# A change to a kernel

A Trainium2 kernel in raw Bass. Each change is traced through the code before it is run; then its result is given, and at the end why.

## The inputs

From the reference program:

~~~python
kernel_name = 'mk_adaln_attn_ffn_d1_seqx_r4_9fc849'
~~~

The reference program's inputs, by name, type and shape:

~~~text
x: float32 [8, 512, 256]
itok_B_0_7: int32 [8]
L0_cond_weight: float32 [8, 256, 256]
L0_cond_bias: float32 [8, 256]
L0_attn_W_Q: float32 [256, 256]
L0_attn_W_K: float32 [256, 256]
L0_attn_W_V: float32 [256, 256]
L0_attn_W_o: float32 [256, 256]
L0_cond2_wi: float32 [1024, 256]
L0_cond2_wo: float32 [256, 1024]
L0_cond2_common_wi_a: float32 [16, 256]
L0_cond2_common_wi_b: float32 [1024, 16]
L0_cond2_common_wo_a: float32 [16, 1024]
L0_cond2_common_wo_b: float32 [256, 16]
L0_cond2_experts_wi_a: float32 [8, 16, 256]
L0_cond2_experts_wi_b: float32 [8, 1024, 16]
L0_cond2_experts_wo_a: float32 [8, 16, 1024]
L0_cond2_experts_wo_b: float32 [8, 256, 16]
L0_ffn_w1: float32 [8, 256, 512]
L0_ffn_b1: float32 [8, 512]
L0_ffn_w2: float32 [8, 512, 512]
L0_ffn_b2: float32 [8, 512]
L0_ffn_w3: float32 [8, 512, 256]
L0_ffn_b3: float32 [8, 256]
L0_ffn_gate_w: float32 [256, 8]
L0_ffn_gate_b: float32 [8]
~~~

## The kernel

This version passes the check below. Parts that the changes do not touch are left out, as marked.

~~~python
from contextlib import ExitStack
import concourse.bass as bass
from concourse import mybir
F32 = mybir.dt.float32
F32R = mybir.dt.float32r
BF16 = mybir.dt.bfloat16
I32 = mybir.dt.int32
U32 = mybir.dt.uint32
ALU = mybir.AluOpType
ACT = mybir.ActivationFunctionType
AX = mybir.AxisListType
P = 128
B, S, D = 8, 512, 256
KD = D // P
TB = S // P
HEADS, DH = 16, 16
STRIP = 64
HC = HEADS * STRIP // P
PART = 32
F = 1024
KF = F // P
R = 16
LORA = D + F + F + D
NE = 8
H = 512
KH = H // P
NT = B * TB
ROW = D + NE
AHEAD = 4
HIT_GROUP = NT // 4
TILES = (2 * B * S + NE * (P - 1)) // P
TW = TILES + TILES % 2
ROUTE_REST = 3072
BIG = 1.0e30
UNITS = TB * HEADS
PAIR = 2
T_LAG, PV_LAG = 1, 2
INV_LAG, RT_LAG, NORM_LAG = 1, 2, 3
STEPS = UNITS // PAIR + NORM_LAG
def units_at(step):
    def units(n):
        return range(PAIR * n, PAIR * n + PAIR) if 0 <= PAIR * n < UNITS else ()
    def tile(n):
        per = HEADS // PAIR
        return n // per if 0 <= n < UNITS // PAIR and n % per == per - 1 else None
    return (units(step), units(step - T_LAG), units(step - PV_LAG),
            tile(step - INV_LAG), tile(step - RT_LAG), tile(step - NORM_LAG))
HID_EARLY = 2
H_PIECES = 4
FILLERS = ([(("hid", j), k) for j in range(HID_EARLY, KF) for k in range(KD)] +
           [(("h", t), piece) for t in range(TB) for piece in range(H_PIECES)] +
           [(("x1", t2), 0) for t2 in range(TB // 2)] + [(("ht", k), 0) for k in range(KD)] +
           [(None, 0), (("gate", 0), 0), (("softmax", 0), 0)])
def filler_at(step):
    return FILLERS[step] if step < len(FILLERS) else (None, 0)
def opening(attends, feeds):
    strips = [[(w, g) for w in ("qs", "ks")] for g in range(HC)]
    qk = [("q", 0), ("k", 0), ("q", 1), ("k", 1)]
    order = [("cond", o) for o in range(KD)]
    for n in range(2 * KD):
        order += [("fold_i", n), qk[n]]
    dense = [("v", 0), ("v", 1), ("x1t", 0), ("x1t", 1)]
    for n in range(4):
        order += [dense[n], ("fold_o", n)] + strips[n]
    for j in range(HID_EARLY):
        order += [("hid", j)] + strips[4 + 2 * j] + strips[5 + 2 * j]
    ours = ("cond", "q", "k", "v", "qs", "ks")
    return [n for n in order if (attends if n[0] in ours else feeds)]
def psum_plan(attends, feeds):
    rings = {"linear": [0, 1, 2, 3], "score": [0, 1, 2], "filler": [3], "t": [4, 5]}
    if not attends:
        rings["filler"] = rings["linear"]
    turn = dict.fromkeys(rings, 0)
    uses = [0] * 8
    plan = {}
    def take(name, kind):
        bank = rings[kind][turn[kind] % len(rings[kind])]
        turn[kind] += 1
        plan[name] = (bank, uses[bank])
        uses[bank] += 1
    for name in opening(attends, feeds):
        take(name, "linear")
    for step in range(STEPS):
        ss, ts, pvs, _, rt, _ = units_at(step) if attends else ((), (), (), None, None, None)
        for s in ss:
            take(("s", s), "score")
        name, piece = filler_at(step)
        if feeds and name is not None and piece == 0 and name[0] != "softmax":
            take(name, "filler")
        for pv in pvs:
            if pv % HEADS == 0:
                bank = 6 + (pv // HEADS) % 2
                plan[("pv", pv // HEADS)] = (bank, uses[bank])
                uses[bank] += 1
        for t in ts:
            take(("t", t), "t")
        if rt is not None:
            take(("rt", rt), "t")
    return plan, uses
assert len(FILLERS) <= STEPS
class Round:
    first_plan, first_uses = psum_plan(True, False)
    full_plan, full_uses = psum_plan(True, True)
    last_plan, last_uses = psum_plan(False, True)
    def __init__(self, b):
        first = isinstance(b, int) and b == 0
        last = isinstance(b, int) and b == B
        self.opening = opening(not last, not first)
        self.n = b
        self.b = None if last else b
        self.p = None if first else b - 1
        self.plan = Round.first_plan if first else Round.last_plan if last else Round.full_plan
    def start(self, i, more=0):
        if isinstance(self.n, int) and self.n == 0:
            return more
        return self.n * Round.full_uses[i] + (Round.first_uses[i] - Round.full_uses[i] + more)
    @staticmethod
    def total(i):
        return Round.first_uses[i] + (B - 1) * Round.full_uses[i] + Round.last_uses[i]
def build_kernel(nc, xT, x_cond_w, x_cond_b, itok, wq, wk, wv, wo, wi_t, wo_t, lora_c, lora_e,
                 gate_w, gate_b, w1, w2, w3, b1, b2, b3, ident, maskd, tri, sel, iota_r, iota_t,
                 tok, thr, out):
    hrows = nc.dram_tensor("hrows", [B * S, ROW], F32, kind="Internal").ap()
    out_rows = out.rearrange("b s d -> (b s) d")
    outer = ExitStack()
    part_a = ExitStack()
    with outer:
        def sb(name, shape, dt, ctx=outer):
            return ctx.enter_context(nc.sbuf_tensor(name, shape, dt))
        def sem(name):
            return outer.enter_context(nc.semaphore(name))
        bank = [outer.enter_context(nc.psum_tensor(f"bank{i}", [P, 512], F32)) for i in range(8)]
        id_f = sb("id_f", [P, P], F32)
        id_b = sb("id_b", [P, P], BF16)
        mask_b = sb("mask_b", [P, P], BF16)
        mask_f = sb("mask_f", [P, P], F32)
        itok_sb = sb("itok_sb", [1, B], I32)
        gb_sb = sb("gb_sb", [P, NE], F32)
        logits = sb("logits", [P, NT, NE], F32)
        tri_f = sb("tri_f", [P, P], F32)
        iota_r_sb = sb("iota_r_sb", [P, P], F32)
        iota_t_sb = sb("iota_t_sb", [P, TW], F32)
        tok_sb = sb("tok_sb", [P, NT], F32)
        thr_sb = sb("thr_sb", [P, 2 * NT + NE], F32)
        attn = ExitStack()
        with attn:
            q_sb = sb("q_sb", [P, HC, S], F32R, attn)
            k_sb = sb("k_sb", [P, HC, S], F32R, attn)
            v_sb = sb("v_sb", [P, TB, HEADS // 2, 2, 2, DH], F32, attn)
            probs = sb("probs", [P, 4, S], F32, attn)
            probs_t = sb("probs_t", [P, 4, S], F32, attn)
# ... lines 152 to 162 left out
        nmax = sb("nmax", [P, 8], F32, part_a)
        rsum = sb("rsum", [P, 2, HEADS], F32, part_a)
        rinv = sb("rinv", [P, HEADS], F32, part_a)
        rrep = sb("rrep", [P, D], F32, part_a)
        rt_sb = sb("rt_sb", [P, D], F32, part_a)
        ot_sb = sb("ot_sb", [P, KD, S], F32, part_a)
        x_high = sb("x_high", [P, KD, S], F32R, part_a)
        x_low = sb("x_low", [P, KD, S], F32R, part_a)
# ... lines 171 to 221 left out
        xgt = sb("xgt", [P, KD, P], F32)
        gid = sb("gid", [P, 1], U32)
        sid = sb("sid", [P, 1], U32)
        wsel = sb("wsel", [P, TILES], F32)
        z1 = sb("z1", [P, H], F32)
        z2 = sb("z2", [P, H], F32)
        g1 = sb("g1", [P, H], F32)
        g2 = sb("g2", [P, H], F32)
        g1t = sb("g1t", [P, KH, P], F32)
        g2t = sb("g2t", [P, KH, P], F32)
        y0 = sb("y0", [P, D], F32)
        y_sb = sb("y_sb", [P, D], F32)
        behind_route = sb("behind_route", [P, ROUTE_REST], F32)
        w1_sb = sb("w1_sb", [P, NE, KD, H], F32)
        w3_sb = sb("w3_sb", [P, NE, KH, D], F32)
        b1_sb = sb("b1_sb", [P, NE, H], F32)
        b2_sb = sb("b2_sb", [P, NE, H], F32)
        b3_sb = sb("b3_sb", [P, NE, D], F32)
        full = [sem(f"bank{i}_filled") for i in range(8)]
        free = [sem(f"bank{i}_drained") for i in range(8)]
        s_itok = sem("s_itok")
        s_const = sem("s_const")
        s_mid = sem("s_mid")
        s_x_high = sem("s_x_high")
        s_x_low = sem("s_x_low")
        s_eff = sem("s_eff")
        s_eff_high = sem("s_eff_high")
        s_hid_high = sem("s_hid_high")
        s_in = sem("s_in")
        s_xres = sem("s_xres")
        s_lora = sem("s_lora")
        s_x1out = sem("s_x1out")
        s_hout = sem("s_hout")
        s_prep = sem("s_prep")
        s_idb = sem("s_idb")
        s_hi = sem("s_hi")
        s_max = sem("s_max")
        s_chain = sem("s_chain")
# ... lines 260 to 288 left out
        N_CONST, N_MID, N_RC = 6, 7, 5
        BX, BT1, BT2, BL1, BL2, BL3 = 0, 1, 2, 3, 4, 5
        block = outer.enter_context(nc.Block())
        def filled(eng, name, rd):
            i, k = rd.plan[name]
            eng.wait_ge(full[i], rd.start(i, k + 1))
        def drained(eng, name, rd):
            i, k = rd.plan[name]
            eng.wait_ge(free[i], rd.start(i, k + 2))
        def vacant(eng, name, rd, after=()):
            least = {rd.plan[name][0]: rd.plan[name][1] + 1}
            for other in after:
                i, k = rd.plan[other]
                least[i] = max(least.get(i, 0), k + 2)
            for i, v in least.items():
                eng.wait_ge(free[i], rd.start(i, v))
        def at(name, rd):
            return bank[rd.plan[name][0]]
        def done(ins, name, rd):
            ins.then_inc(full[rd.plan[name][0]], 1)
        def taken(ins, name, rd):
            ins.then_inc(free[rd.plan[name][0]], 1)
        FOLDS = 2 * KD + KF // 2
        def fold_index(n):
            return n[1] + (2 * KD if n[0] == "fold_o" else 0)
        def on_act(t):
            return t % 4 == 3
        before_b = [Round.total(i) for i in range(8)]
        PRE_BANK, ID_BANK = 0, 1
        b_uses = [1, 1, 0, 0, 0, 0, 0, 0]
        before_c = [before_b[i] + b_uses[i] for i in range(8)]
        @block.sync
        def _(sp):
            sp.dma_start(itok_sb[:, :], itok).then_inc(s_itok, 16)
            sp.dma_start(wq_raw[:, :, :], wq).then_inc(s_const, 16)
            sp.wait_ge(s_itok, 16)
            def expert_of(b):
                return sp.value_load(itok_sb[0:1, bass.ds(b, 1)], min_val=0, max_val=NE - 1)
            def load_in(b, e):
                sp.dma_start(x_in[:, :, :], xT[bass.ds(b, 1), :, :, :].rearrange("o p k t -> (o p) k t")
                             ).then_inc(s_in, 16)
                sp.dma_start(wc_sb[:, :, :], x_cond_w[bass.ds(e, 1), :, :, :].rearrange("o p k t -> (o p) k t")
                             ).then_inc(s_in, 16)
                sp.dma_start(bc_sb[:, :], x_cond_b[bass.ds(e, 1), :, :].rearrange("o p k -> (o p) k")
                             ).then_inc(s_in, 16)
            def load_lora(e):
                for r, c in ((R, 0), (3 * R, D + F)):
                    sp.dma_start(lora[r:r + R, :], lora_e[bass.ds(e, 1), :, c:c + D + F].rearrange("o r n -> (o r) n")
                                 ).then_inc(s_lora, 16)
            def load_res(b):
                sp.dma_start(x_res[:, :, :], xT[bass.ds(b, 1), :, :, :].rearrange("o p k t -> (o p) k t")
                             ).then_inc(s_xres, 16)
            def value(rd, name, more):
                i, k = rd.plan[name]
                v = rd.start(i, k + more)
                return v if isinstance(v, int) else sp.snap(v)
            def wait_for(rd, sems, names, values):
                for name, v in zip(names, values):
                    sp.wait_ge(sems[rd.plan[name][0]], v)
                    sp.sem_inc(s_tick, 1)
            conds = [("cond", o) for o in range(KD)]
# ... lines 350 to 352 left out
            def turn(rd, last=False):
                if rd.b is not None:
                    if not last:
                        b1_ = rd.b + 1 if isinstance(rd.b, int) else sp.snap(rd.b + 1)
                        e_next = expert_of(b1_)
                        v_read = value(rd, conds[-1], 1)
                        v_cond = [value(rd, n, 2) for n in conds]
                    if rd.p is not None:
                        e = expert_of(rd.b)
                if rd.p is not None:
                    p = rd.p if isinstance(rd.p, int) else sp.snap(rd.p)
                    v_hdone = rd.p + 1 if isinstance(rd.p, int) else rd.b
                    v_x1t = [value(rd, n, 2) for n in x1ts]
                    v_fold = [value(rd, n, 1) for n in folds]
                    v_x1 = [value(rd, n, 2) for n in x1s]
                if rd.b is not None and not last:
                    wait_for(rd, full, conds[-1:], [v_read])
                    wait_for(rd, free, conds, v_cond)
                    load_in(b1_, e_next)
                if rd.p is not None:
                    if rd.b is not None:
                        wait_for(rd, free, x1ts, v_x1t)
                        load_res(rd.b)
                        wait_for(rd, full, folds, v_fold)
                        load_lora(e)
                    wait_for(rd, free, x1s, v_x1)
                    sp.dma_start(out[bass.ds(p, 1), :, :].rearrange("o (t p) d -> p (o t) d", p=P),
                                 x1_sb[:, :, :]).then_inc(s_x1out, 16)
                    sp.wait_ge(s_hdone, v_hdone)
                    sp.sem_inc(s_tick, 1)
                    sp.dma_start(hrows[bass.ds(p * S, S), :].rearrange("(t p) d -> p t d", p=P),
                                 h_sb[:, :, :]).then_inc(s_hout, 16)
# ... lines 385 to 391 left out
            sp.dma_start(wo_sb[:, :, :], wo).then_inc(s_mid, 16)
            sp.dma_start(lora[0:R, :], lora_c[:, 0:D + F]).then_inc(s_mid, 16)
            sp.dma_start(lora[2 * R:3 * R, :], lora_c[:, D + F:LORA]).then_inc(s_mid, 16)
            load_lora(e0)
            load_res(0)
            sp.dma_start(wi_base[:, :, :], wi_t).then_inc(s_mid, 16)
            sp.dma_start(wf_base[:, :, :], wo_t).then_inc(s_mid, 16)
            sp.dma_start(gw_sb[:, :, :], gate_w).then_inc(s_mid, 16)
            sp.dma_start(gb_sb[:, :], gate_b.partition_broadcast(P)).then_inc(s_mid, 16)
            turn(Round(0))
            with sp.Fori(1, B - 1) as b:
                turn(Round(b))
            turn(Round(B - 1), last=True)
            sp.dma_start(tri_f[:, :], tri).then_inc(s_rconst, 16)
            sp.dma_start(iota_r_sb[:, :], iota_r).then_inc(s_rconst, 16)
            sp.dma_start(iota_t_sb[:, :], iota_t).then_inc(s_rconst, 16)
            sp.dma_start(tok_sb[:, :], tok).then_inc(s_rconst, 16)
            sp.dma_start(thr_sb[:, :], thr).then_inc(s_rconst, 16)
            for i in range(8):
                sp.wait_ge(full[i], Round(B).start(i))
                sp.wait_ge(free[i], Round(B).start(i) + 1)
            for e in range(NE):
                sp.dma_start(w2_sb[:, e, :, :], w2[e]).then_inc(s_w2, 16)
            turn(Round(B))
            sp.wait_ge(s_x1out, 16 * B + 1)
            sp.wait_ge(s_hout, 16 * B + 1)
            for i in range(8):
                sp.wait_ge(full[i], before_b[i])
                sp.wait_ge(free[i], before_b[i] + 1)
            for e in range(NE):
                sp.dma_start(w1_sb[:, e, :, :], w1[e]).then_inc(s_w1, 16)
            sp.dma_start(b1_sb[:, :, :].rearrange("p e d -> p (e d)"), b1.partition_broadcast(P)).then_inc(s_bias, 16)
            sp.dma_start(b2_sb[:, :, :].rearrange("p e d -> p (e d)"), b2.partition_broadcast(P)).then_inc(s_bias, 16)
            sp.dma_start(b3_sb[:, :, :].rearrange("p e d -> p (e d)"), b3.partition_broadcast(P)).then_inc(s_bias, 16)
            for e in range(NE):
                sp.dma_start(w3_sb[:, e, :, :], w3[e]).then_inc(s_w3, 16)
            sp.wait_ge(s_add, 16 * TILES)
        @block.tensor
        def _(pe):
            for i in range(8):
                pe.sem_inc(free[i], 1)
            def mm(*a, **k):
                return nc.tensor.matmul(*a, **k)
            def product(rd, n, piece=None):
                what, m = n
                if what == "softmax":
                    return
                b, p = rd.b, rd.p
                def dst():
                    return at(n, rd)
                if what == "cond":
                    if m == 0:
                        pe.wait_ge(s_in, b * 48 + 48)
                    vacant(pe, n, rd)
                    for k in range(KD):
                        ins = mm(dst()[:, :], wc_sb[:, k, m * P:(m + 1) * P], x_in[:, k, :],
                                 start=(k == 0), stop=(k == KD - 1))
                elif what in ("q", "k"):
# ... lines 450 to 465 left out
                    for u in range(2):
                        ins = mm(dst()[:, :], sel_sb[r:r + PART, slot + u, :], parts[r:r + PART, c, slot + u, :],
                                 start=(u == 0), stop=(u == 1))
                elif what == "fold_i":
                    if m == 0:
                        pe.wait_ge(s_lora, p * 32 + 32)
                    k, fh = m // 2, m % 2
                    vacant(pe, n, rd)
                    ins = mm(dst()[:, :], lora[0:2 * R, k * P:(k + 1) * P], lora[0:2 * R, D + fh * 512:D + (fh + 1) * 512],
                             start=True, stop=True)
                elif what == "fold_o":
                    vacant(pe, n, rd)
                    for u in range(2):
                        j = 2 * m + u
                        ins = mm(dst()[:, u * D:(u + 1) * D], lora[2 * R:4 * R, j * P:(j + 1) * P],
                                 lora[2 * R:4 * R, F:F + D], start=True, stop=True)
                elif what == "x1t":
                    if m == 0:
                        for i in (6, 7):
                            pe.wait_ge(free[i], rd.start(i, 1))
                    vacant(pe, n, rd)
                    for k in range(KD):
                        ins = mm(dst()[:, :], wo_sb[:, k, m * P:(m + 1) * P], ot_sb[:, k, :],
                                 start=(k == 0), stop=(k == KD - 1))
                elif what == "hid":
                    if piece in (None, 0):
                        vacant(pe, n, rd, ([("fold_i", n4) for n4 in range(2 * KD)] +
                                           [("x1t", o) for o in range(KD)]) if m == 0 else ())
                    if m == 0:
                        pe.wait_ge(s_x_low, p * KD + KD)
                    for k in range(KD) if piece is None else (piece,):
                        cols = slice(m * P, (m + 1) * P)
                        for w, x in ((wi_high, x_high), (wi_high, x_low), (wi_low, x_high)):
                            ins = mm(dst()[:, :], w[:, k, cols], x[:, k, :], start=(k == 0 and w is wi_high and x is x_high),
                                     stop=(k == KD - 1 and w is wi_low))
                    if piece not in (None, KD - 1):
                        return
                elif what == "h":
# ... lines 504 to 534 left out
            def turn(rd):
                b, p = rd.b, rd.p
                for n in rd.opening:
                    product(rd, n)
                values = [("v", t2) for t2 in range(TB // 2)] + [(w, g) for g in range(HC) for w in ("qs", "ks")]
                for step in range(STEPS):
                    n_fill, piece = filler_at(step) if p is not None else (None, 0)
                    if b is None:
                        if n_fill is not None:
                            product(rd, n_fill, piece)
                        continue
                    ss, ts, pvs, _, rt, _ = units_at(step)
                    for s in ss:
                        w = (s // HEADS + 1) * P
                        vacant(pe, ("s", s), rd, values if s == 0 else ())
                        mm(at(("s", s), rd)[:, w - P:w], id_b[:, :], mask_b[:, :], start=True, stop=False,
                           skip_group_check=True)
                    for s in ss:
                        i, h = divmod(s, HEADS)
                        g, r = h // 2, STRIP * (h % 2)
                        n = ("s", s)
                        w = (i + 1) * P
                        done(mm(at(n, rd)[:, 0:w], q_sb[r:r + STRIP, g, i * P:(i + 1) * P],
                                k_sb[r:r + STRIP, g, 0:w], start=False, stop=True,
                                skip_group_check=True), n, rd)
                    if n_fill is not None:
                        product(rd, n_fill, piece)
                    for pv in pvs:
                        i, h = divmod(pv, HEADS)
                        n = ("pv", i)
                        if h == 0:
                            vacant(pe, n, rd, [("t", pv)])
                        else:
                            drained(pe, ("t", pv), rd)
                        r, col = PART * (h % 8 // 2), P * (h // 8)
                        for kb in range(i + 1):
                            ins = mm(at(n, rd)[r:r + PART, col:col + P],
                                     v_sb[:, kb, h // 2, h % 2, :, :].rearrange("p a d -> p (a d)"),
                                     probs_t[:, pv % 4, kb * P:(kb + 1) * P],
                                     start=(h % 2 == 0 and kb == 0), stop=(h % 2 == 1 and kb == i))
                        if h == HEADS - 1:
                            done(ins, n, rd)
                    for t in ts:
                        n = ("t", t)
                        vacant(pe, n, rd, [("s", t)])
                        for kb in range(t // HEADS + 1):
                            ins = nc.tensor.transpose(at(n, rd)[:, kb * P:(kb + 1) * P],
                                                      probs[:, t % 4, kb * P:(kb + 1) * P], id_f[:, :])
                        done(ins, n, rd)
                    if rt is not None:
                        n = ("rt", rt)
                        pe.wait_ge(s_rrep, b * TB + (rt + 1))
                        vacant(pe, n, rd)
                        for k in range(KD):
                            ins = nc.tensor.transpose(at(n, rd)[:, k * P:(k + 1) * P],
                                                      rrep[:, k * P:(k + 1) * P], id_f[:, :])
                        done(ins, n, rd)
# ... lines 592 to 601 left out
            pe.wait_ge(s_rconst, 16 * N_RC)
            pe.wait_ge(free[PRE_BANK], before_b[PRE_BANK] + 1)
            mm(bank[PRE_BANK][:, 0:NT * NE], tri_sb[:, :], hots[:, :, :].rearrange("p t e -> p (t e)"),
               start=True, stop=False, skip_group_check=True)
            for t in range(NT):
                later = NT - t
                ins = mm(bank[PRE_BANK][:, (t + 1) * NE:(NT + 1) * NE].rearrange("p (t e) -> p t e", e=NE),
                         ones_b[:, :], hots[:, t, :].unsqueeze(1).to_broadcast([P, later, NE]),
                         start=False, stop=(t == NT - 1), skip_group_check=True)
            ins.then_inc(full[PRE_BANK], 1)
            pe.wait_ge(free[ID_BANK], before_b[ID_BANK] + 1)
            for n in range(2 * NT // HIT_GROUP):
                pe.wait_ge(s_hit_r, n + 1)
# ... lines 615 to 622 left out
            def experts(j):
                pe.load(e_regs, etab[0:1, bass.ds(max(j, 0), 1) if isinstance(j, int) else bass.ds(j, 1), :]
                         .rearrange("p o d -> p (o d)"))
                e = [pe.snap(reg, min_val=0, max_val=NE - 1) for reg in e_regs]
                return [None] * -j + e if isinstance(j, int) and j < 0 else e
            def up(i, j):
                return before_c[i] + 1 + j
            def x_trans(j):
                pe.wait_ge(s_xg, 16 * j + 16)
                pe.wait_ge(free[BX], up(BX, j))
                for k in range(KD):
                    ins = nc.tensor.transpose(bank[BX][:, k * P:(k + 1) * P], xg[:, k * P:(k + 1) * P], id_f[:, :])
                ins.then_inc(full[BX], 1)
            def layer1(j, e):
                pe.wait_ge(free[BX], up(BX, j) + 1)
                for k in range(KD):
                    ins = mm(bank[BL1][:, :], xgt[:, k, :],
                             w1_sb[:, bass.ds(e, 1), k, :].rearrange("p o n -> p (o n)"),
                             start=(k == 0), stop=(k == KD - 1))
                ins.then_inc(full[BL1], 1)
            def g_trans(j, g, s_g, bt):
                pe.wait_ge(s_g, j + 1)
                pe.wait_ge(free[bt], up(bt, j))
                for k in range(KH):
                    ins = nc.tensor.transpose(bank[bt][:, k * P:(k + 1) * P], g[:, k * P:(k + 1) * P], id_f[:, :])
                ins.then_inc(full[bt], 1)
            def layer2(j, e, half):
                if half == 0:
                    pe.wait_ge(free[BT1], up(BT1, j) + 1)
                for k in range(2 * half, 2 * half + 2):
                    ins = mm(bank[BL2][:, :], g1t[:, k, :],
                             w2_sb[:, bass.ds(e, 1), k, :].rearrange("p o n -> p (o n)"),
                             start=(k == 0), stop=(k == KH - 1))
                if half == 1:
                    ins.then_inc(full[BL2], 1)
            def layer3(j, e):
                pe.wait_ge(free[BT2], up(BT2, j) + 1)
                pe.wait_ge(free[BL3], up(BL3, j))
                for k in range(KH):
                    ins = mm(bank[BL3][:, 0:D], g2t[:, k, :],
                             w3_sb[:, bass.ds(e, 1), k, :].rearrange("p o n -> p (o n)"),
                             start=(k == 0), stop=(k == KH - 1))
                ins.then_inc(full[BL3], 1)
            def step(j, has):
                e = experts(j)
# ... lines 668 to 691 left out
        def _(act):
# ... lines 693 to 697 left out
            act.sem_inc(s_x1out, 1)
            def take(rd, n, piece=None):
                what, m = n
                b, p = rd.b, rd.p
                if what == "cond":
                    if m == 0:
                        act.wait_ge(s_in, b * 48 + 48)
                    filled(act, n, rd)
                    ins = nc.scalar.activation(cond[:, m, :], at(n, rd)[:, :], ACT.Identity, bias=bc_sb[:, m:m + 1])
                elif what in ("q", "k"):
                    filled(act, n, rd)
                    nc.scalar.copy(parts[:, m, 0 if what == "q" else 2, :], at(n, rd)[:, :]).then_inc(s_hi, 1)
                    return
                elif what == "v":
                    filled(act, n, rd)
                    v_ps = at(n, rd)[:, :].rearrange("p (t s e d) -> p t s e d", t=2, e=2, d=DH)
                    nc.scalar.copy(v_sb[:, 2 * m:2 * m + 2, :, 0, 0, :], v_ps[:, :, :, 0, :])
                    ins = nc.scalar.copy(v_sb[:, 2 * m:2 * m + 2, :, 1, 1, :], v_ps[:, :, :, 1, :])
                elif what == "qs":
                    filled(act, n, rd)
                    ins = nc.scalar.copy(q_sb[:, m, :], at(n, rd)[:, :])
                elif what == "x1t":
                    drained(act, n, rd)
                    nc.scalar.copy(x_high[:, m, :], x1t[:, m, :]).then_inc(s_x_high, 1)
                    return
                elif what in ("fold_i", "fold_o"):
                    act.wait_ge(s_eff, p * FOLDS + (fold_index(n) + 1))
                    if what == "fold_i":
                        dst = wi_high[:, m // 2, m % 2 * 512:(m % 2 + 1) * 512]
                    else:
                        dst = wf_high[:, 2 * m:2 * m + 2, :].rearrange("p j d -> p (j d)")
                    nc.scalar.copy(dst, at(n, rd)[:, :]).then_inc(s_eff_high, 1)
                    return
                elif what == "hid" and piece in (None, KD - 1):
                    filled(act, n, rd)
                    nc.scalar.activation(hid_high[:, m, :], at(n, rd)[:, :], ACT.Relu).then_inc(s_hid_high, 1)
                    return
                elif what == "ht" and m == 1:
                    filled(act, n, rd)
                    ins = nc.scalar.copy(ht_sb[:, 1, :], at(n, rd)[:, :])
                elif what == "gate":
                    act.wait_ge(s_gneg, p + 1)
                    nc.scalar.activation(gexp[:, :, :], gexp[:, :, :], ACT.Exp).then_inc(s_gexp, 1)
                    return
                elif what == "x1":
                    if m == 0:
                        act.wait_ge(s_x1out, p * 16 + 1)
                    filled(act, n, rd)
                    ins = nc.scalar.copy(x1_sb[:, 2 * m:2 * m + 2, :].rearrange("p t d -> p (t d)"), at(n, rd)[:, :])
                else:
                    return
                taken(ins, n, rd)
            def turn(rd):
                b, p = rd.b, rd.p
                for n in rd.opening:
                    take(rd, n)
                for step in range(STEPS):
                    n_fill, piece = filler_at(step) if p is not None else (None, 0)
                    if b is None:
                        if n_fill is not None:
                            take(rd, n_fill, piece)
                        continue
                    ss, ts, _, _, rt, _ = units_at(step)
                    for s in ss:
                        i, h = divmod(s, HEADS)
                        n = ("s", s)
                        act.wait_ge(s_max, b * UNITS + (s + 1))
                        if h == 0 and i >= 2:
                            act.wait_ge(s_rrep, b * TB + (i - 1))
                        taken(nc.scalar.activation(probs[:, s % 4, 0:(i + 1) * P], at(n, rd)[:, 0:(i + 1) * P], ACT.Exp,
                                                   bias=nmax[:, s % 8:s % 8 + 1], accum_out=rsum[:, i % 2, h:h + 1]),
                              n, rd)
                    if n_fill is not None:
                        take(rd, n_fill, piece)
                    for t in ts:
                        if on_act(t):
                            n = ("t", t)
                            w = (t // HEADS + 1) * P
                            filled(act, n, rd)
                            taken(nc.scalar.copy(probs_t[:, t % 4, 0:w], at(n, rd)[:, 0:w]), n, rd)
                    if rt is not None:
                        n = ("rt", rt)
                        filled(act, n, rd)
                        if rt > 0:
                            drained(act, ("pv", rt - 1), rd)
                        taken(nc.scalar.copy(rt_sb[:, :], at(n, rd)[:, 0:D]), n, rd)
# ... lines 784 to 787 left out
            def gelu(j, z, g, s_z, s_g):
                act.wait_ge(s_z, j + 1)
                nc.scalar.activation(g[:, :], z[:, :], ACT.Gelu).then_inc(s_g, 1)
            def step(j, has):
                if has(2):
                    gelu(j + 2, z1, g1, s_z1, s_g1)
                if has(1):
                    gelu(j + 1, z2, g2, s_z2, s_g2)
# ... lines 796 to 802 left out
        def _(dve):
            V = nc.vector
            dve.wait_ge(s_const, 16 * N_CONST)
            V.tensor_scalar(wq_raw[:, :, :].rearrange("p k n -> p (k n)"), wq_raw[:, :, :].rearrange("p k n -> p (k n)"),
                            DH ** -0.5, None, ALU.mult).then_inc(s_prep, 1)
            dve.sem_inc(s_hout, 1)
            def low_part(rd, n):
# ... lines 810 to 815 left out
                elif what in ("fold_i", "fold_o"):
# ... lines 817 to 822 left out
                    taken(V.scalar_tensor_tensor(low, high.bitcast(F32), -1.0, at(n, rd)[:, :], ALU.mult, ALU.add),
                          n, rd)
            def take(rd, n, piece=None):
                what, m = n
                b, p = rd.b, rd.p
                if what in ("q", "k"):
                    slot = 0 if what == "q" else 2
                    dve.wait_ge(s_hi, b * (2 * KD) + (2 * m + slot // 2 + 1))
                    filled(dve, n, rd)
                    ins = V.scalar_tensor_tensor(parts[:, m, slot + 1, :], parts[:, m, slot, :].bitcast(F32), -1.0,
                                                 at(n, rd)[:, :], ALU.mult, ALU.add)
                elif what == "ks":
                    filled(dve, n, rd)
                    ins = V.tensor_copy(k_sb[:, m, :], at(n, rd)[:, :])
                elif what in ("fold_i", "fold_o"):
                    filled(dve, n, rd)
                    if what == "fold_i":
                        base = wi_base[:, m // 2, m % 2 * 512:(m % 2 + 1) * 512]
                    else:
                        base = wf_base[:, 2 * m:2 * m + 2, :].rearrange("p j d -> p (j d)")
                    V.scalar_tensor_tensor(at(n, rd)[:, :], at(n, rd)[:, :], 2.0, base, ALU.mult, ALU.add
                                           ).then_inc(s_eff, 1)
                    return
                elif what == "x1t":
                    if m == 0:
                        dve.wait_ge(s_xres, p * 16 + 16)
                    filled(dve, n, rd)
                    ins = V.tensor_tensor(x1t[:, m, :], at(n, rd)[:, :], x_res[:, m, :], ALU.add)
                elif what == "hid" and piece in (None, KD - 1):
                    dve.wait_ge(s_hid_high, p * KF + (m + 1))
                    ins = V.scalar_tensor_tensor(hid_low[:, m, :], at(n, rd)[:, :], 0.0,
                                                 hid_high[:, m, :].bitcast(F32), ALU.max, ALU.subtract)
                elif what == "h" and piece == H_PIECES - 1:
                    if m == 0:
                        dve.wait_ge(s_hout, p * 16 + 1)
                    filled(dve, n, rd)
                    ins = V.tensor_copy(h_sb[:, m, 0:D], at(n, rd)[:, 0:D])
                elif what == "ht" and m == 0:
                    filled(dve, n, rd)
                    ins = V.tensor_copy(ht_sb[:, 0, :], at(n, rd)[:, :])
                elif what == "gate":
                    filled(dve, n, rd)
                    taken(V.tensor_tensor(glog[:, :, :], at(n, rd)[:, 0:TB * NE].rearrange("p (t e) -> p t e", e=NE),
                                          gb_sb[:, :].unsqueeze(1).to_broadcast([P, TB, NE]), ALU.add), n, rd)
                    drained(dve, n, rd)
                    V.tensor_copy(logits[:, bass.ds(p * TB, TB), :], glog[:, :, :])
                    V.tensor_reduce(gmax[:, :], glog[:, :, :], AX.X, ALU.max).then_inc(s_gchain, 1)
# ... lines 870 to 873 left out
                elif what == "softmax":
# ... lines 875 to 879 left out
                    V.tensor_tensor(h_sb[:, :, D:ROW], gexp[:, :, :], ginv[:, :].unsqueeze(2).to_broadcast([P, TB, NE]),
                                    ALU.mult).then_inc(s_hdone, 1)
                    return
                else:
                    return
                taken(ins, n, rd)
            def turn(rd):
                b, p = rd.b, rd.p
                for before, n in zip([None] + rd.opening, rd.opening + [None]):
                    if n is not None:
                        take(rd, n)
                    if before is not None:
                        low_part(rd, before)
                for step in range(STEPS):
                    n_fill, piece = filler_at(step) if p is not None else (None, 0)
                    if b is None:
                        if n_fill is not None:
                            take(rd, n_fill, piece)
                        continue
                    ss, ts, _, inv, _, norm = units_at(step)
                    for s in ss:
                        n = ("s", s)
                        filled(dve, n, rd)
                        V.tensor_reduce(nmax[:, s % 8:s % 8 + 1], at(n, rd)[:, 0:(s // HEADS + 1) * P], AX.X, ALU.max,
                                        negate=True).then_inc(s_max, 1)
                    for t in ts:
                        if not on_act(t):
                            n = ("t", t)
                            w = (t // HEADS + 1) * P
                            filled(dve, n, rd)
                            taken(V.tensor_copy(probs_t[:, t % 4, 0:w], at(n, rd)[:, 0:w]), n, rd)
                    if n_fill is not None:
                        take(rd, n_fill, piece)
                    if inv is not None:
                        drained(dve, ("s", inv * HEADS + HEADS - 1), rd)
                        V.reciprocal(rinv[:, :], rsum[:, inv % 2, :]).then_inc(s_chain, 1)
                        dve.wait_ge(s_chain, b * TB + (inv + 1))
                        V.tensor_copy(rrep[:, :].rearrange("p (h d) -> p h d", d=DH),
                                      rinv[:, :].unsqueeze(2).to_broadcast([P, HEADS, DH])).then_inc(s_rrep, 1)
                    if norm is not None:
                        n = ("pv", norm)
                        drained(dve, ("rt", norm), rd)
                        filled(dve, n, rd)
                        taken(V.tensor_tensor(ot_sb[:, :, norm * P:(norm + 1) * P],
                                              at(n, rd)[:, 0:D].rearrange("p (k t) -> p k t", k=KD),
                                              rt_sb[:, :].rearrange("p (k t) -> p k t", k=KD), ALU.mult), n, rd)
            turn(Round(0))
            dve.wait_ge(s_mid, 16 * N_MID)
            with dve.Fori(1, B) as b:
                turn(Round(b))
            turn(Round(B))
            links = [0]
            def link(ins):
                links[0] += 1
                ins.then_inc(s_rchain, 1)
                dve.wait_ge(s_rchain, links[0])
            def over_e(ap):
                return ap.unsqueeze(2).to_broadcast([P, NT, NE])
            for i in range(8):
                dve.wait_ge(full[i], before_b[i])
                dve.wait_ge(free[i], before_b[i] + 1)
            dve.wait_ge(s_rconst, 16 * N_RC)
            link(V.memset(ones_b[:, :], 1.0))
            link(V.tensor_copy(tri_sb[:, :], tri_f[:, :]))
            link(V.memset(etab[:, :, :], 0))
            link(V.memset(tbase[:, :], 0.0))
            for c in range(2):
                src = logits if c == 0 else lg2
                link(V.tensor_reduce(m1[:, :], src[:, :, :], AX.X, ALU.max))
                link(V.tensor_tensor(rk[:, :, :], src[:, :, :], over_e(m1[:, :]), ALU.is_equal))
                link(V.tensor_tensor(rk[:, :, :], rk[:, :, :],
                                     thr_sb[:, 2 * NT:2 * NT + NE].unsqueeze(1).to_broadcast([P, NT, NE]), ALU.mult))
                link(V.tensor_reduce(m1[:, :], rk[:, :, :], AX.X, ALU.max))
                link(V.tensor_tensor(hot[c][:, :, :], rk[:, :, :], over_e(m1[:, :]), ALU.is_equal))
                if c == 0:
                    link(V.scalar_tensor_tensor(lg2[:, :, :].rearrange("p t e -> p (t e)"),
                                                hot[0][:, :, :].rearrange("p t e -> p (t e)"), -BIG,
                                                logits[:, :, :].rearrange("p t e -> p (t e)"), ALU.mult, ALU.add))
            V.tensor_tensor(hots[:, :, :], hot[0][:, :, :], hot[1][:, :, :], ALU.add).then_inc(s_ohot, 1)
            dve.wait_ge(full[PRE_BANK], before_b[PRE_BANK] + 1)
            link(V.tensor_tensor(cmpt[:, :, :],
                                 bank[PRE_BANK][:, NT * NE:(NT + 1) * NE].unsqueeze(2).to_broadcast([P, NE, 2 * NT]),
                                 thr_sb[:, 0:2 * NT].unsqueeze(1).to_broadcast([P, NE, 2 * NT]), ALU.is_gt))
            link(V.tensor_reduce(ntile[:, :], cmpt[:, :, :], AX.X, ALU.add))
            for e in range(NE):
                link(V.tensor_tensor(tbase[:, e + 1:e + 2], tbase[:, e:e + 1], ntile[:, e:e + 1], ALU.add))
            V.scalar_tensor_tensor(pre[:, :, :], tbase[:, 0:NE].unsqueeze(1).to_broadcast([P, NT, NE]), float(P),
                                   bank[PRE_BANK][:, 0:NT * NE].rearrange("p (t e) -> p t e", e=NE),
                                   ALU.mult, ALU.add).then_inc(free[PRE_BANK], 1)
            dve.wait_ge(free[PRE_BANK], before_b[PRE_BANK] + 2)
            for c in range(2):
                link(V.tensor_tensor(rk[:, :, :], hot[c][:, :, :], pre[:, :, :], ALU.mult))
                link(V.tensor_reduce(slot[:, :], rk[:, :, :], AX.X, ALU.add))
                link(V.tensor_copy(s_i[:, 0, :], slot[:, :]))
                link(V.tensor_scalar(s_i[:, 1, :], s_i[:, 0, :], 7, None, ALU.arith_shift_right))
                link(V.tensor_copy(s_j[:, c, :], s_i[:, 1, :]))
                link(V.scalar_tensor_tensor(s_r[:, c, :], s_j[:, c, :], -float(P), slot[:, :], ALU.mult, ALU.add))
            for n in range(2 * NT // HIT_GROUP):
                c, t0 = divmod(n * HIT_GROUP, NT)
# ... lines 979 to 983 left out
                for t in range(HIT_GROUP):
                    ins = V.tensor_scalar(hit_v[:, n % 2, t, :], iota_t_sb[:, :], s_j[:, c, t0 + t:t0 + t + 1],
                                          tok_sb[:, t0 + t:t0 + t + 1], ALU.is_equal, ALU.mult)
                ins.then_inc(s_hit_v, 1)
            link(V.tensor_tensor(starts[:, :, :], iota_t_sb[0:1, 0:TILES].unsqueeze(2).to_broadcast([1, TILES, NE - 1]),
# ... lines 989 to 992 left out
            dve.wait_ge(s_hitu, 2 * NT // HIT_GROUP)
            V.tensor_copy(ids_g[:, :], bank[ID_BANK][:, 0:TILES]).then_inc(free[ID_BANK], 1)
            dve.wait_ge(free[ID_BANK], before_b[ID_BANK] + 2)
            link(V.tensor_scalar(ids_f[:, :], ids_g[:, :], -1.0, 0.0, ALU.add, ALU.max))
            link(V.tensor_copy(gather_id[:, :], ids_f[:, :]))
            link(V.tensor_scalar(ids_f[:, :], ids_g[:, :], 0.0, float(2 * B * S), ALU.is_equal, ALU.mult))
            link(V.scalar_tensor_tensor(ids_f[:, :], ids_g[:, :], -1.0, ids_f[:, :], ALU.add, ALU.add))
            V.tensor_copy(scatter_id[:, :], ids_f[:, :]).then_inc(s_route, 1)
# ... lines 1001 to 1003 left out
            def experts(j):
                dve.load(e_regs, etab[0:1, bass.ds(max(j, 0), 1) if isinstance(j, int) else bass.ds(j, 1), :]
                         .rearrange("p o d -> p (o d)"))
                e = [dve.snap(reg, min_val=0, max_val=NE - 1) for reg in e_regs]
                return [None] * -j + e if isinstance(j, int) and j < 0 else e
            def up(i, j):
                return before_c[i] + 1 + j
            def fl(i, j):
                return before_b[i] + (1 if i == PRE_BANK else 0) + 1 + j
            def x_evac(j, e):
                dve.wait_ge(s_xg, 16 * j + 16)
                V.tensor_copy(wsel[:, bass.ds(j, 1)], xg[:, bass.ds(e + D, 1)]).then_inc(s_wsel, 1)
                dve.wait_ge(full[BX], fl(BX, j))
                V.tensor_copy(xgt[:, :, :].rearrange("p k t -> p (k t)"), bank[BX][:, 0:D]).then_inc(free[BX], 1)
            def add_bias(j, e, bl, z, bias, s_z):
                dve.wait_ge(full[bl], fl(bl, j))
                V.tensor_tensor(z[:, :], bank[bl][:, :], bias[:, bass.ds(e, 1), :].rearrange("p o n -> p (o n)"),
                                ALU.add).then_inc(s_z, 1)
            def t_evac(j, bt, gt):
                dve.wait_ge(full[bt], fl(bt, j))
                V.tensor_copy(gt[:, :, :].rearrange("p k t -> p (k t)"), bank[bt][:, :]).then_inc(free[bt], 1)
            def first(d):
                return True
            def step(j, has):
# ... lines 1028 to 1030 left out
                if has(0):
                    t_evac(j, BT2, g2t)
                    dve.wait_ge(full[BL3], fl(BL3, j))
                    V.tensor_tensor(y0[:, :], bank[BL3][:, 0:D], b3_sb[:, bass.ds(e[0], 1), :].rearrange("p o n -> p (o n)"),
                                    ALU.add).then_inc(free[BL3], 1)
                    dve.wait_ge(free[BL3], up(BL3, j) + 1)
                    if has is not first:
                        dve.wait_ge(s_add, 16 * j)
                    V.tensor_scalar(y_sb[:, :], y0[:, :], wsel[:, bass.ds(j, 1)], None, ALU.mult).then_inc(s_y, 1)
                if has(3):
                    x_evac(j + 3, e[3])
# ... lines 1042 to 1053 left out
        def _(pool):
            nc.gpsimd.memset(v_sb[:, :, :, :, :, :].rearrange("p t s e a d -> p (t s e a d)"), 0.0).then_inc(s_vzero, 1)
            pool.wait_ge(s_route, 1)
            pool.wait_ge(s_hout, 16 * B + 1)
            pool.wait_ge(s_x1out, 16 * B + 1)
            def gather(j, vj1):
                nc.gpsimd.tensor_copy(gid[:, :], gather_id[:, bass.ds(j, 1)]).then_inc(s_gid, 1)
                pool.wait_ge(s_gid, vj1)
                pool.sem_inc(s_tick, 1)
                nc.gpsimd.indirect_dma_start(
                    xg[:, :], None, hrows, bass.IndirectOffsetOnAxis(ap=gid[:, 0:1], axis=0),
                    bounds_check=B * S - 1, oob_is_err=False).then_inc(s_xg, 16)
            def scatter(j, vj1):
                nc.gpsimd.tensor_copy(sid[:, :], scatter_id[:, bass.ds(j, 1)]).then_inc(s_sid, 1)
                pool.wait_ge(s_sid, vj1)
                pool.wait_ge(s_y, vj1)
                pool.sem_inc(s_tick, 1)
                nc.gpsimd.indirect_dma_start(
                    out_rows, bass.IndirectOffsetOnAxis(ap=sid[:, 0:1], axis=0), y_sb[:, :], None,
                    bounds_check=B * S - 1, oob_is_err=False, compute_op=ALU.add).then_inc(s_add, 16)
            def xg_free(v_bank, v_sel):
                pool.wait_ge(full[BX], v_bank)
                pool.sem_inc(s_tick, 1)
                pool.wait_ge(s_wsel, v_sel)
                pool.sem_inc(s_tick, 1)
            filled_x = before_b[BX] + b_uses[BX]
            gather(0, 1)
            for j in range(3):
                xg_free(filled_x + j + 1, j + 1)
                gather(j + 1, j + 2)
            scatter(0, 1)
            xg_free(filled_x + 4, 4)
            gather(4, 5)
            with pool.Fori(1, TILES - 4) as j:
                v_added, v_j1, v_j4, v_j5 = (pool.snap(v) for v in (16 * j, j + 1, j + 4, j + 5))
                v_bx = pool.snap(j + (filled_x + 4))
                pool.wait_ge(s_add, v_added)
                scatter(j, v_j1)
                xg_free(v_bx, v_j4)
                gather(v_j4, v_j5)
            for j in range(TILES - 4, TILES):
                pool.wait_ge(s_add, 16 * j)
                scatter(j, j + 1)
_OUTS = [((B, S, D), "float32")]
def kernel(**inputs):
# ... lines 1099 to 1102 left out
    def chunked(w):
        n, k, m = w.shape
        return w.reshape(n, k // P, P, m).transpose(0, 2, 1, 3)
    def get(name):
        return _np.asarray(inputs[name])
    def lora_rows(wi_a, wi_b, wo_a, wo_b):
        return _np.concatenate([wi_a, wi_b.swapaxes(-1, -2), wo_a, wo_b.swapaxes(-1, -2)], axis=-1)
    iota = _np.arange(P, dtype=_np.float32)
    data = {
# ... lines 1112 to 1134 left out
        "sel": _np.stack([_np.tile(_np.kron(_np.eye(2), _np.kron(rows, _np.eye(DH))), (P // PART, 1))
                          for rows in ([[1, 0, 1, 0]], [[0, 1, 0, 1]], [[1, 1, 0, 0]], [[0, 0, 1, 1]])],
                         axis=1).astype(_np.float32),
        "iota_r": _np.tile(iota, (P, 1)),
        "iota_t": _np.tile(_np.arange(TW, dtype=_np.float32), (P, 1)),
        "tok": (_np.arange(NT)[None, :] * P + _np.arange(P)[:, None] + 1).astype(_np.float32),
        "thr": _np.tile(_np.concatenate([_np.arange(2 * NT) * P, NE - _np.arange(NE)]).astype(_np.float32), (P, 1)),
# ... lines 1142 to 1144 left out
    for name, a in data.items():
        a = _np.ascontiguousarray(a)
        arrays[f"in_{name}"] = a
        args.append(nc.dram_tensor(f"in_{name}", a.shape, _mybir.dt.from_np(a.dtype), kind="ExternalInput").ap())
    for i, (shape, dtype) in enumerate(_OUTS):
        dt = _mybir.dt.from_np(_np.dtype(dtype))
        args.append(nc.dram_tensor(f"out_{i}", shape, dt, kind="ExternalOutput").ap())
# ... lines 1152 to 1155 left out
~~~

## The check

Each version is built for the chip and then run in the instruction-level simulator with its race detector on. The run must end, and the outputs must be finite and agree with the reference within bounds. A version can fail by a data race, a semaphore race, a deadlock, NaN or inf, wrong values, a read of memory that it has not written, or a refusal by the build. The simulator fills memory that was never written with NaN and refuses most reads of bytes that still belong to an earlier tile.

## Change 1, to the kernel above

~~~diff
--- before.py
+++ after.py
@@ -32,6 +32,7 @@
 TW = TILES + TILES % 2
 ROUTE_REST = 3072
 BIG = 1.0e30
+PV_BANK = 6
 UNITS = TB * HEADS
 PAIR = 2
 T_LAG, PV_LAG = 1, 2
@@ -67,7 +68,8 @@
     ours = ("cond", "q", "k", "v", "qs", "ks")
     return [n for n in order if (attends if n[0] in ours else feeds)]
 def psum_plan(attends, feeds):
-    rings = {"linear": [0, 1, 2, 3], "score": [0, 1, 2], "filler": [3], "t": [4, 5]}
+    rings = {"linear": [0, 1, 2, 3, 7], "score": [0, 1, 2], "filler": [3, 7], "t": [4, 5],
+             "pv": [PV_BANK]}
     if not attends:
         rings["filler"] = rings["linear"]
     turn = dict.fromkeys(rings, 0)
@@ -89,9 +91,7 @@
             take(name, "filler")
         for pv in pvs:
             if pv % HEADS == 0:
-                bank = 6 + (pv // HEADS) % 2
-                plan[("pv", pv // HEADS)] = (bank, uses[bank])
-                uses[bank] += 1
+                take(("pv", pv // HEADS), "pv")
         for t in ts:
             take(("t", t), "t")
         if rt is not None:
@@ -315,7 +315,7 @@
             return t % 4 == 3
         before_b = [Round.total(i) for i in range(8)]
         PRE_BANK, ID_BANK = 0, 1
-        b_uses = [1, 1, 0, 0, 0, 0, 0, 0]
+        b_uses = [1, 1] + [0] * (8 - 2)
         before_c = [before_b[i] + b_uses[i] for i in range(8)]
         @block.sync
         def _(sp):
@@ -481,8 +481,7 @@
                                  lora[2 * R:4 * R, F:F + D], start=True, stop=True)
                 elif what == "x1t":
                     if m == 0:
-                        for i in (6, 7):
-                            pe.wait_ge(free[i], rd.start(i, 1))
+                        pe.wait_ge(free[PV_BANK], rd.start(PV_BANK, 1))
                     vacant(pe, n, rd)
                     for k in range(KD):
                         ins = mm(dst()[:, :], wo_sb[:, k, m * P:(m + 1) * P], ot_sb[:, k, :],
@@ -902,6 +901,13 @@
                         filled(dve, n, rd)
                         V.tensor_reduce(nmax[:, s % 8:s % 8 + 1], at(n, rd)[:, 0:(s // HEADS + 1) * P], AX.X, ALU.max,
                                         negate=True).then_inc(s_max, 1)
+                    if norm is not None:
+                        n = ("pv", norm)
+                        drained(dve, ("rt", norm), rd)
+                        filled(dve, n, rd)
+                        taken(V.tensor_tensor(ot_sb[:, :, norm * P:(norm + 1) * P],
+                                              at(n, rd)[:, 0:D].rearrange("p (k t) -> p k t", k=KD),
+                                              rt_sb[:, :].rearrange("p (k t) -> p k t", k=KD), ALU.mult), n, rd)
                     for t in ts:
                         if not on_act(t):
                             n = ("t", t)
@@ -916,13 +922,6 @@
                         dve.wait_ge(s_chain, b * TB + (inv + 1))
                         V.tensor_copy(rrep[:, :].rearrange("p (h d) -> p h d", d=DH),
                                       rinv[:, :].unsqueeze(2).to_broadcast([P, HEADS, DH])).then_inc(s_rrep, 1)
-                    if norm is not None:
-                        n = ("pv", norm)
-                        drained(dve, ("rt", norm), rd)
-                        filled(dve, n, rd)
-                        taken(V.tensor_tensor(ot_sb[:, :, norm * P:(norm + 1) * P],
-                                              at(n, rd)[:, 0:D].rearrange("p (k t) -> p k t", k=KD),
-                                              rt_sb[:, :].rearrange("p (k t) -> p k t", k=KD), ALU.mult), n, rd)
             turn(Round(0))
             dve.wait_ge(s_mid, 16 * N_MID)
             with dve.Fori(1, B) as b:
~~~

### Trace

1. The hunks, in order.
 - Constant `PV_BANK = 6`.
 - `rings`: "linear" gains bank 7, "filler" becomes `[3, 7]`, "pv" is `[6]`. In rounds with no attention, "filler" aliases the five linear banks.
 - The pv plan entry goes through `take`; tiles 0 to 3 all land in bank 6.
 - `b_uses` is rewritten.
 - The x1t guard waits on `free[6]` only.
 - On the Vector queue, the norm block (`ot_sb`, `rt_sb`, bank 6) moves from the end of a step to between the score maxima and the probs_t copies.

2. `[1, 1] + [0] * (8 - 2)` has eight entries, equal to the old list. `before_c` and the expert phase's offsets keep their form, and that phase names banks 0 to 5 only. `take(name, "pv")` indexes `turn["pv"]`, which `dict.fromkeys(rings, 0)` creates.

3. Does plan order still match issue order per bank? The plan takes scores, filler, pv, t, rt; the PE turn issues scores, filler, pv, t, rt. Bank 7 is used by opening items, then fillers, exactly in program order. Uses in a full round: linear 2+4+4+2+2+4+16+2 = 36, filler 6+4+2+2+1 = 15, score 64, t 64+4 = 68, pv 4. `start(i)` reads `full_uses` and `first_uses`, both built from the same plan, so round 0 returns `more`, round 1 gives `first_uses[i] + more`, and round 8 adds seven full rounds. The counts agree.

4. One pv bank: can PE and Vector block each other? Tile i opens at pv = 16i, PE step 8i+2, with `vacant(pe, n, rd, [("t", pv)])`. That needs the drain of tile i-1, whose norm satisfies step-3 = 8(i-1)+7, step 8i+2 as well. For i=1 both fall at step 10. On PE, step 10 issues scores 20 and 21, the filler, then pv 16, then t 18 and 19. In the old position, Vector would have waited for t 18 before the norm, and PE would not reach t 18: a cycle. The new position needs checking by itself.

5. At step 10 Vector waits for scores 20 and 21, issued by PE before its pv wait. The norm then waits on `drained(dve, ("rt", 0), rd)` and `filled` for pv 0. Unit 15 is a pv at PE step 9, which increments `full[6]`. rt 0 is issued at the end of PE step 9, after `s_rrep` from Vector's inv at step 8. Scalar drains rt 0 in its step 9, after exp of 18 and 19 (maxima from Vector step 9) and t 17 or 16 work. Its guard `if rt > 0` is not entered for rt 0; for rt 1 it wants norm 0 (step 10) at step 17. Nothing in that list depends on PE beyond the scores of step 10, so the cycle is absent. The t half of the wait, unit 16, is transposed at PE step 9 and copied by Vector in step 9.

6. A middle and a last trip. i=3: PE opens at step 26 and norm 2 runs at Vector step 26, rt 2 at step 25. Norm 3 runs at step 34, the last of 35 steps, where `ts` is empty. The next round's pv 0 wants free[6] at start+1, met by norm 3 of the previous round. Does the filler at step 26, ahead of pv on PE, need Vector's same-step filler take? `take(rd, n_fill, piece)` for step 26 can drain only what PE issues by step 26, so PE's filler there can depend only on earlier steps' drains. No wait is added.

7. Did the moved block serve as an order for anything between old and new place? In a step with norm (8i+2), inv is None (inv falls at 8i). The copies write `probs_t`; the fillers write h, hid, x1t-side buffers; none is `ot_sb` or `rt_sb`. `rrep` is rewritten at step 8(i+1), still after the norm's wait for rt. Both waits (`drained` rt, `filled` pv) travel with the block, and the `taken` increment stays attached to the operation itself.

8. The x1t guard. `rd.start(6, 1)` equals all previous-round uses of bank 6 plus the initial one. The four norms, each writing 128 columns of `ot_sb`, all raise `free[6]`, so the wait covers all of `ot_sb`. Bank 7 no longer carries pv, so losing its wait loses nothing; its own reuse is covered by `vacant`. Norm 0 of the current round overwrites `ot_sb` after Vector's `filled` for x1t, which follows PE's reads.

9. Bank 7 now has PE, Scalar and Vector users. Could two touch it at once, or could `free[7]` get unordered increments? Each PE use waits for every earlier drain through `vacant`, and each drain follows `full[7]`. For fold_i, Scalar waits on `s_eff` and Vector's low part drains; for hid, Vector waits on `s_hid_high` before reading. The multi-piece hid and h groups keep one bank, taken at piece 0, and the next filler goes to the other bank. Zero-region clearing therefore stays in separate banks.

10. Wider rings remove implied waits. Which readers leaned on them? In round 0 q0 is item 2, k0 is 3, qs0 is 7 and ks0 is 8: with five banks, qs0 still waits for q0 and ks0 for k0. In full rounds q0 and k0 are items 3 and 5, qs0 is 12. `hid` 0 names fold_i and x1t explicitly, and score 0 names v, qs and ks. In the last round fo3 is item 9 in bank 7, and hid 6, the fifth filler, reuses it before h 0.

11. Fillers formerly serialised by bank 3: h after hid 7, gate after ht. The product lines for h, ht and gate are left out. The old last round already spread fillers over four banks: hid 7 in bank 1, h 0 in bank 2, ht 0 and 1 in banks 0 and 1, gate in bank 2. `vacant` did not imply those dependencies there, so the passing version needed separate waits, addressed through the plan.

12. SP's `value` and `wait_for` take banks from `rd.plan`, so x1, x1t, fold and cond items are followed. Its whole-bank loops cover all eight banks. Operand legality: the norm reads one PSUM and one SBUF tensor as before; h and gate drains read only columns their products write, and pv covers four quadrants by 256 columns. Fresh bytes in bank 7 are not exposed.

13. Weighing. The riskiest new dependence is PE's reopening of bank 6 in the very step of its norm; it closes because the norm now stands before `for t in ts` and its inputs come from step 8i+1 or earlier. Second is the two-bank filler ring over partly unseen products, supported by the older four-bank last round. No fault follows from the printed lines; the forecast is a pass.

Verdict before the run: it passes the check (chance of passing: 90 in 100).

### Result

The version passed the check.

## Why change 1 passed

A near version failed with a data race:

~~~text
PsumBankConflict: PSUM bank conflict (core 0): PE WRITE(bank6) and the earlier DVE READ(bank6) both use PSUM bank 6, partitions 32-63, and nothing orders them: the earlier instruction is DVE instruction #53 and engine PE is only synchronized with DVE instructions through #52.
Prior Instruction I-4242 : DVE TensorTensor wait:S[bank6_filled]>=1 out=[dt.float32@ot_sb_set:[[1024, 128], [512, 2], [1, 128]]] in=[dt.float32@bank6_set:[[512, 128], [1, 256]], dt.float32@rt_sb_set:[[256, 128], [1, 256]]] op=AluOpType.mult  update:S[bank6_drained]++1
[cut]
~~~

From that version to this one (the hunks that bear on the fault; 8 others are left out):

~~~diff
--- before.py
+++ after.py
@@ -69,9 +69,10 @@
     return [n for n in order if (attends if n[0] in ours else feeds)]
 def psum_plan(attends, feeds):
-    rings = {"linear": [0, 1, 2, 3, 8], "score": [0, 1, 2], "filler": [3, 8], "t": [4, 5]}
+    rings = {"linear": [0, 1, 2, 3, 7], "score": [0, 1, 2], "filler": [3, 7], "t": [4, 5],
+             "pv": [PV_BANK]}
     if not attends:
         rings["filler"] = rings["linear"]
     turn = dict.fromkeys(rings, 0)
-    uses = [0] * BANKS
+    uses = [0] * 8
     plan = {}
     def take(name, kind):
@@ -91,7 +92,5 @@
         for pv in pvs:
             if pv % HEADS == 0:
-                bank = 6 + (pv // HEADS) % 2
-                plan[("pv", pv // HEADS)] = (bank, uses[bank])
-                uses[bank] += 1
+                take(("pv", pv // HEADS), "pv")
         for t in ts:
             take(("t", t), "t")
@@ -132,5 +131,4 @@
             return outer.enter_context(nc.semaphore(name))
         bank = [outer.enter_context(nc.psum_tensor(f"bank{i}", [P, 512], F32)) for i in range(8)]
-        bank = bank[0:6] + [bank[6][:, 0:D], bank[6][:, D:2 * D], bank[7]]
         id_f = sb("id_f", [P, P], F32)
         id_b = sb("id_b", [P, P], BF16)
@@ -905,4 +902,11 @@
                         V.tensor_reduce(nmax[:, s % 8:s % 8 + 1], at(n, rd)[:, 0:(s // HEADS + 1) * P], AX.X, ALU.max,
                                         negate=True).then_inc(s_max, 1)
+                    if norm is not None:
+                        n = ("pv", norm)
+                        drained(dve, ("rt", norm), rd)
+                        filled(dve, n, rd)
+                        taken(V.tensor_tensor(ot_sb[:, :, norm * P:(norm + 1) * P],
+                                              at(n, rd)[:, 0:D].rearrange("p (k t) -> p k t", k=KD),
+                                              rt_sb[:, :].rearrange("p (k t) -> p k t", k=KD), ALU.mult), n, rd)
                     for t in ts:
                         if not on_act(t):
@@ -919,11 +923,4 @@
                         V.tensor_copy(rrep[:, :].rearrange("p (h d) -> p h d", d=DH),
                                       rinv[:, :].unsqueeze(2).to_broadcast([P, HEADS, DH])).then_inc(s_rrep, 1)
-                    if norm is not None:
-                        n = ("pv", norm)
-                        drained(dve, ("rt", norm), rd)
-                        filled(dve, n, rd)
-                        taken(V.tensor_tensor(ot_sb[:, :, norm * P:(norm + 1) * P],
-                                              at(n, rd)[:, 0:D].rearrange("p (k t) -> p k t", k=KD),
-                                              rt_sb[:, :].rearrange("p (k t) -> p k t", k=KD), ALU.mult), n, rd)
             turn(Round(0))
             dve.wait_ge(s_mid, 16 * N_MID)
~~~

The tightest place is tile 1 reopening bank 6, at PE step 10, the step in which Vector runs norm 0. `take(("pv", pv // HEADS), "pv")` gives both tiles bank 6, so `vacant(pe, n, rd, [("t", pv)])` for pv 16 waits on `free[6]`, which the norm's `taken` raises. PE's writes then follow Vector's read. The norm stands before `for t in ts`, so it no longer needs t 18, which PE issues after pv 16; in its old place that would be a cycle (by the code, not run).

The near version split one physical bank: `bank[6][:, 0:D], bank[6][:, D:2 * D]`. Tile 1 used index 7, whose `free[7]` held its initial increment and said nothing of norm 0. Norm 0 was last in Vector's step. The message names the norm's `ot_sb`/`rt_sb` TensorTensor against a PE write at partitions 32-63. That write is likely pv 18, at `r` = 32, in step 11: it waits for t 18's copy, an operation ahead of the norm, which fits "only synchronized with DVE instructions through #52".

The deciding rule is in the message and in the Trainium skill's PSUM page: two engines must be kept apart per bank and 32-partition quadrant, even on disjoint columns.

On a chip. No chip run of this version is shown, and a pass in the simulator leaves that open.

The trace in hindsight. The forecast was right. Steps 4 and 5 decided it: the reopening wait on bank 6 and the norm placed ahead of t 18.
Step 5, "t 17 or 16 work": Scalar has none there, since 16 % 4 = 0 and 17 % 4 = 1 fail `on_act`; Vector copies both.
Step 7, "x1t-side buffers": `FILLERS` holds no x1t; Vector's fillers write `hid_low`, `h_sb`, `ht_sb` and the gate and softmax buffers.
Steps 9 to 12 lean on lines left out: `low_part`, the qs and ks products, and the h, ht and gate products; step 10 drew no conclusion for qs 0 in full rounds. The pass settles these doubts for the simulator only. The other counts, 36, 15, 64, 68 and 4 uses among them, recount correctly.

To carry over. When PSUM accumulators are regrouped over fewer physical banks, check that the semaphore guarding each reopening covers the last reader of that physical bank and quadrant, and that this reader waits for nothing the producer issues after the reopening.
